# Typed-edge graph layer, three graph convolutions, batch norms, residual and layer norm

A Trainium2 kernel in raw Bass, and a series of changes to it. Each change is traced through the code, then its result is given.

The kernel first builds a table of transformed node rows per edge type, tests the edge list, and branches on `bad` to a quick or a general path. On the quick path, 25 rounds turn edges into one-hot matmuls, fill the adjacency blocks `A` and store the first layer's rows in `x1_dram`. Four passes `q` then multiply the 25 source blocks of `Yhl`, split into a high and a low half, by `A` into seven chunks of `acc`. For `q` of 1 to 3, PE's `job` makes seven groups of products in `pst`, ACT's `high` and DVE's `low` scale them by `dcc` into `Yhl`, and `k_js`, `k_jd`, `k_jh` and `k_jf` pass each group on. DVE evacuates chunks into `S` behind `k_ch`, and the last pass is turned back into rows, joined with the stored rows and normalised.

## The inputs

The reference program's inputs, by name, type and shape:

~~~text
x: float32 [3125, 128]
src: int32 [53125]
dst: int32 [53125]
edge_type_8: int32 [53125]
L0_gnn_W_w: float32 [8, 128, 128]
L0_gnn_W_al: float32 [8, 128, 128]
L0_gnn_W_ar: float32 [8, 128, 128]
L0_gnn_W_res: float32 [128, 128]
L0_gnn_b_res: float32 [128]
L1_gnn_W1: float32 [128, 128]
L1_gnn_b1: float32 [128]
L1_gnn_g1: float32 [128]
L1_gnn_be1: float32 [128]
L1_gnn_W2: float32 [128, 128]
L1_gnn_b2: float32 [128]
L1_gnn_g2: float32 [128]
L1_gnn_be2: float32 [128]
L1_gnn_W3: float32 [128, 128]
L1_gnn_b3: float32 [128]
~~~

## The kernel

This version passes the check below. Parts that the changes do not touch are left out, as marked.

~~~python
import concourse.bass as bass
from concourse import mybir
from contextlib import ExitStack, contextmanager
import numpy as np
F32 = mybir.dt.float32
F16 = mybir.dt.float16
I32 = mybir.dt.int32
ALU = mybir.AluOpType
ACT = mybir.ActivationFunctionType
AX = mybir.AxisListType
P = 128
N = 3125
F = 128
E = 53125
T = 8
EPS = 1e-5
NB = (N + P - 1) // P
LAST = N - (NB - 1) * P
NPAD = NB * P
KT = (E + P - 1) // P
KG = KT + NB + 1
EB = 4
ER = KT // EB
EW = EB * P
ETAIL = E - (ER - 1) * EW
CH = 448
NCH = 7
DW = NCH * CH
NOWHERE = 4095
RING = 4
ROUNDS = (NB - 1) // RING
TB = E // N
MARGIN = 5
GW = 16
GB = P // GW
NG = DW // GW
GH = NG // 2
GR = 32
GROWS = 12
GE = GR * GROWS
GT = GE // P
KW = NB * GW
CROWS = (KT * P + GE) // GR
NTHR = 9
GCODE = 1 << 16
KCODE = 1 << 7
PAD_EDGE = (NOWHERE // GW) * GCODE
TR = 3
TROUNDS = (NB - 1) // TR
BATCH = [(0, 5), (5, 9), (9, 13), (13, 17)]
OHS = 6
AHS = 4
S1 = 13
S2 = 21
def constants():
    c = np.zeros((P, 8 + NTHR + 2 * EB), np.float32)
    p = np.arange(ER)
    gb = (p * EW * N) // (E * GW) - 3
    c[:ER, 0] = EW
    c[ER - 1, 0] = ETAIL
    c[:LAST, 3] = 1
    for h in range(2):
        c[:GH, 1 + h] = GCODE * (GH * h + np.arange(GH))
    for m in range(NTHR):
        c[:ER, 8 + m] = GW * (gb + m)
    for b in range(EB):
        k = EB * p + b
        j, i = k // TB, k % TB
        low = i < MARGIN
        base = P * (j - low)
        width = np.where(low | (i >= TB - MARGIN), 2 * P, P)
        c[:ER, 8 + NTHR + b] = base
        c[:ER, 8 + NTHR + EB + b] = np.where(j == NB - 1, NOWHERE, base + width - 1)
    return c
# ... lines 75 to 82 left out
class Chain:
    def __init__(self, eng, sem):
        self.eng, self.sem, self.n, self.at = eng, sem, 0, 0
    def step(self, ins):
        self.n += 1
        ins.then_inc(self.sem, 1)
        self.eng.wait_ge(self.sem, self.at + self.n)
    @contextmanager
    def rounds(self, first, last, per):
        n0 = self.n
        with self.eng.Fori(first, last) as i:
            self.at = (i - first) * per if first else i * per
            yield i
# ... lines 96 to 98 left out
def build(nc, x, src, dst, etype, W_w, W_res, b_res, W1, b1, g1, be1, W2, b2, g2, be2, W3, b3, const, masks, out):
    ctx = ExitStack()
    with ctx:
        def sb(name, shape, dt):
            return ctx.enter_context(nc.sbuf_tensor(name, shape, dt))
        def sem(name):
            return ctx.enter_context(nc.semaphore(name))
        table = nc.dram_tensor("node_table", (NPAD, T * 2 * F), F16, kind="Internal").ap()
        table_rows = table.rearrange("n (t f) -> (n t) f", f=2 * F)
        res_dram = nc.dram_tensor("residual_rows", (NPAD, F), F32, kind="Internal").ap()
        y_dram = nc.dram_tensor("y_rows", (NPAD, F), F32, kind="Internal").ap()
        dis_dram = nc.dram_tensor("degree_roots", (NB, P), F32, kind="Internal").ap()
        x1_dram = nc.dram_tensor("x1_rows", (NPAD, F), F32, kind="Internal").ap()
        packed = nc.dram_tensor("packed_edges", (CROWS, GR), I32, kind="Internal").ap()
# ... lines 113 to 138 left out
        U = sb("U", [P, 8 * F], F32)
        def u(a, n=1):
            return U[:, a * F:(a + n) * F]
        w1t, w2t, w3t, w4t, xs1, hbr, ob1, hb1 = (u(a) for a in range(8))
        R = sb("R", [P, 6400], F32)
        S = R[:, 0:NPAD]
# ... lines 145 to 151 left out
        A = sb("A", [P, NB, DW], F16)
        Aflat = A[:, :, :].rearrange("p s d -> p (s d)")
        taken = [0]
        def early(n, dt=F32, parts=P):
            a = taken[0]
            taken[0] += n
            assert taken[0] * 2 <= NB * DW
            return Aflat[0:parts, 2 * a:2 * (a + n)].bitcast(dt)
# ... lines 160 to 198 left out
        acc = ctx.enter_context(nc.psum_tensor("acc", [P, NCH, 512], F32))
        pst = ctx.enter_context(nc.psum_tensor("pst", [P, 4, P], F32))
# ... lines 201 to 234 left out
        def blk(c):
            return bass.ds(c * P, P)
        def over_blocks(eng, body):
            with eng.Fori(0, ROUNDS) as i:
                for b in range(RING):
                    body(i * RING + b, i, b)
            body(NB - 1, ROUNDS, 0)
        def rounds_of(b):
            return ROUNDS + (b == 0)
        def table_stored(b):
            return 16 * (TROUNDS + (b == 0)) + 16
        def chunk(c):
            return bass.ds(c * CH, CH)
        def unsorted(eng):
            eng.wait_ge(s_flag, 1)
            return eng.value_load(flag[0:1, 0:1], min_val=0, max_val=1)
# ... lines 251 to 337 left out
        def agg_done(eng, q):
            eng.wait_ge(g_mm, base_mm[q] + 2 + stages[q][1])
# ... lines 340 to 352 left out
            def result(stage, dram):
                def body(c, i, b):
                    sp.wait_ge(g_blk, NB * stage + c + 1)
                    rows = LAST if dram is out and isinstance(c, int) else P
                    sp.dma_start(dram[bass.ds(c * P, rows), :], ob[0:rows, b, :]).then_inc(g_st[b], 16)
                return body
            sp.sem_inc(g_rs, 16)
            def residual_rows(c):
                rows = LAST if isinstance(c, int) else P
                sp.wait_ge(g_rt, c + 1)
                sp.dma_start(xs[0:rows, 0, :], x[bass.ds(c * P, rows), :]).then_inc(g_rl, 16)
                sp.wait_ge(g_ro, c + 2)
                sp.dma_start(res_dram[blk(c), :], rs[:, 0, :]).then_inc(g_rs, 16)
# ... lines 366 to 378 left out
                def both(c, i, b):
                    load(c, i, b)
                    put(c, i, b)
# ... lines 382 to 384 left out
        def general_pool(pool):
# ... lines 386 to 390 left out
            nc.gpsimd.iota(iota, pattern=[[1, DW]], base=0, channel_multiplier=0,
                           allow_small_or_imprecise_dtypes=True).then_inc(g_const, 1)
            agg_pool(pool, 1)
            for j in range(4):
# ... lines 395 to 397 left out
        def general_act(act):
# ... lines 399 to 410 left out
                def body(c, i, b):
                    act.wait_ge(g_tr, NB * stage + c + 1)
                    act.sem_inc(s_pass, 1)
                    kw = {} if bias is None else dict(bias=bias, scale=scale)
                    nc.scalar.activation(hb[:, b, :], gS[:, blk(c)], func, **kw).then_inc(g_hb, 1)
                return body
            def dis_block(c, i, b):
                act.wait_ge(g_tr, c + 1)
                act.sem_inc(s_pass, 1)
                nc.scalar.copy(hb[:, b, :], gB[:, blk(c)]).then_inc(g_hb, 1)
# ... lines 421 to 424 left out
            for c in range(NCH):
                nc.scalar.activation(gS[:, chunk(c)], acc[:, c, 0:CH], ACT.Copy, scale=scl[:, 8:9]).then_inc(g_drain, 1)
            act.wait_ge(g_drain, 2 * NCH)
            first = copy_block(1, ACT.Copy)
# ... lines 429 to 462 left out
            def fin_block(c, i, b):
                first(c, i, b)
                act.wait_ge(g_var, nvar + c * 2 + 1)
                nc.scalar.activation(sd[:, 0:1], mv[:, 0, 1:2], ACT.Sqrt, bias=eps[:], scale=1.0).then_inc(g_var, 1)
            act.wait_ge(g_tr, RING + NB * 6)
            over_blocks(act, fin_block)
        def general_dve(dve):
# ... lines 470 to 481 left out
            def dis_block(c, i, b):
                dve.wait_ge(g_tr, RING + c + 1)
                nc.vector.tensor_copy(disC[:, bass.ds(c, 1)], pst[:, b % 2, 0:1]).then_inc(g_blk2, 1)
            over_blocks(dve, dis_block)
            agg_dve(dve, 1)
            def norm(c, nv):
                vq.step(nc.vector.bn_stats(bst[:, 0, :], w3t))
                dve.sem_inc(s_pass, 1)
                nc.vector.bn_aggr(mv[:, 0, :], bst[:, 0, :]).then_inc(g_var, 1)
                dve.wait_ge(g_var, nv + c * 2 + 2)
                vq.step(nc.vector.reciprocal(sd[:, 1:2], sd[:, 0:1]))
            def write_out(c, b, stored, nblk):
                dve.wait_ge(g_st[b], stored)
                nc.vector.tensor_scalar(ob[:, b, :], w3t, mv[:, 0, 0:1], sd[:, 1:2], ALU.subtract,
                                        ALU.mult).then_inc(g_blk, 1)
                dve.wait_ge(g_blk, nblk + c + 1)
# ... lines 498 to 514 left out
                def y_block(c, i, b):
                    dve.wait_ge(g_tr, RING + NB * (2 + j) + c + 1)
                    dve.wait_ge(g_st[b], 16 * ((j + 1) * rounds_of(b) + i) + 16)
                    nc.vector.tensor_scalar(ob[:, b, :], pst[:, b % 2, :], disC[:, bass.ds(c, 1)], None,
                                            ALU.mult).then_inc(g_blk, 1)
# ... lines 520 to 546 left out
        def general_pe(pe):
# ... lines 548 to 550 left out
            with pe.Fori(0, NB) as c:
# ... lines 552 to 555 left out
                nc.tensor.matmul(pst[:, 1, :], hb[:, 0, :], Wres[:], start=True, stop=False)
                nc.tensor.matmul(pst[:, 1, :], ones[0:1, :], bres[:], start=False, stop=True).then_inc(g_rm, 1)
            pe.wait_ge(g_ro, NB + 1)
            for j in range(2):
# ... lines 560 to 567 left out
            def dis_block(c, i, b):
                pe.wait_ge(g_hb, c + 1)
                pe.wait_ge(g_blk2, c + 1)
                nc.tensor.transpose(pst[:, b % 2, :], hb[:, b, :], ident[:]).then_inc(g_tr, 1)
# ... lines 572 to 574 left out
            def l0_block(c, i, b):
                pe.wait_ge(g_hb, NB + c + 1)
                nc.tensor.transpose(pst[:, b % 2, :], hb[:, b, :], ident[:]).then_inc(g_tr, 1)
                pe.wait_ge(g_blk, c + 1)
                nc.tensor.transpose(pst[:, 2 + b % 2, :], ob[:, b, :], ident[:]).then_inc(g_tr2, 1)
            over_blocks(pe, l0_block)
            pe.wait_ge(g_back, NB)
            for j in range(4):
                def y_block(c, i, b):
                    pe.wait_ge(g_hb, NB * (2 + j) + c + 1)
                    pe.wait_ge(g_blk, NB * (j + 1) + c)
                    nc.tensor.matmul(pst[:, b % 2, :], hb[:, b, :], Wc[:, min(j, 2), :], start=True,
                                     stop=True).then_inc(g_tr, 1)
                over_blocks(pe, y_block)
                agg_pe(pe, 2 + j)
            def fin_block(c, i, b):
                pe.wait_ge(g_hb, NB * 6 + c + 1)
                pe.wait_ge(g_blk, NB * 5 + c)
                nc.tensor.transpose(pst[:, b % 2, :], hb[:, b, :], ident[:]).then_inc(g_tr, 1)
            over_blocks(pe, fin_block)
        def batch_norm(vq, j):
            vq.step(nc.vector.reciprocal(sd[:, 1:2], sd[:, 0:1]))
            vq.step(nc.vector.tensor_tensor(gs[:, 0:1], sd[:, 1:2], cols[:, 3 * j + 1:3 * j + 2], ALU.mult))
            vq.step(nc.vector.tensor_tensor(sd[:, 1:2], mv[:, 0, 0:1], gs[:, 0:1], ALU.mult))
            return nc.vector.tensor_tensor(gs[:, 1:2], cols[:, 3 * j + 2:3 * j + 3], sd[:, 1:2], ALU.subtract)
        def power_scale(vq, rows, at, n, times=None):
            b = small[:, 12:12 + n]
            vq.step(nc.vector.reduce_max(b, rows, axis=AX.X))
            if times is not None:
                vq.step(nc.vector.tensor_scalar(b, b, times, None, ALU.mult))
            vq.step(nc.vector.tensor_scalar(b, b, 1e-30, None, ALU.max))
            vq.step(nc.vector.tensor_scalar(b.bitcast(I32), b.bitcast(I32), 0x7F800000, None, ALU.bitwise_and))
            vq.step(nc.vector.tensor_scalar(scl[:, 8 + at:8 + at + n], b, 2.0 ** -14, None, ALU.mult))
            vq.step(nc.vector.reciprocal(scl[:, at:at + n], scl[:, 8 + at:8 + at + n]))
# ... lines 609 to 659 left out
        HALF = MARGIN
        L0B = 7 - 1
        NGR = (NB + 3) // 4
        NJ = 1 + (NB - 1) // 4
        first_in = U[:, 512:512 + F]
        def group_in(k):
            return U[:, k * F:(k + 1) * F]
# ... lines 667 to 675 left out
        def batches(last):
            return BATCH[:2] if last else BATCH
        def tiles_of(last, q):
            a, e = batches(last)[q]
            return a, min(e, KT - TB * (NB - 1)) if last else e
        def over_rounds(eng, body):
            body(0, True, False)
            with eng.Fori(1, NB - 1) as j:
                body(j, False, False)
            body(NB - 1, False, True)
        def bank_of(j):
            return j % 2
        def bank(b):
            return b if isinstance(b, int) else bass.ds(b, 1)
# ... lines 690 to 703 left out
        def quick_sp(sp):
# ... lines 705 to 707 left out
            def load(m):
                if not isinstance(m, int) or m:
                    sp.wait_ge(k_z, m)
                rows = LAST if isinstance(m, int) and m == NB - 1 else P
                sp.dma_start(xs1[0:rows], x[bass.ds(m * P, rows), :]).then_inc(k_ldm, 16)
            def store(m):
                sp.wait_ge(k_ob, m + 1)
                sp.dma_start(x1_dram[blk(m), :], ob1).then_inc(k_x1s, 16)
# ... lines 716 to 727 left out
            sp.wait_ge(k_x1s, 16 * NB + 16)
            sp.dma_start(x1a, x1_dram[0:S1 * P, :].rearrange("(c p) f -> p c f", p=P)).then_inc(k_x1l, 16)
            sp.dma_start(x1b, x1_dram[S1 * P:NPAD, :].rearrange("(c p) f -> p c f", p=P)).then_inc(k_x1l, 16)
            for g in range(NGR):
                sp.wait_ge(k_fo, g + 1)
# ... lines 733 to 739 left out
        def quick_act(act):
# ... lines 741 to 746 left out
            def finish_exp(m):
                act.wait_ge(k_z, m + 1)
                nc.scalar.activation(w2t, w1t, ACT.Exp).then_inc(k_ex, 1)
            def finish_roots(m):
                act.wait_ge(k_var, m + 1)
                nc.scalar.activation(sd[:, 0:1], mv[:, 0, 1:2], ACT.Sqrt, bias=eps[:], scale=1.0)
                nc.scalar.activation(sd[:, 1:2], small[:, 20:21], ACT.Sqrt).then_inc(k_sq, 1)
            def finish_turn(m):
                act.wait_ge(k_tx, m + 1)
                nc.scalar.copy(hb1, acc[:, 4, 0:F]).then_inc(k_hbx, 1)
            def residual(m):
                act.wait_ge(k_rt, m + 1)
                nc.scalar.copy(hbr, pst[:, 0, :]).then_inc(k_rh, 1)
            def residual_out(m):
                act.wait_ge(k_rm, m + 1)
                nc.scalar.copy(rs1[:], pst[:, 1, :]).then_inc(k_ro, 1)
            def finish_y(m):
                act.wait_ge(k_y, m + 1)
                act.sem_inc(s_pass, 1)
                nc.scalar.activation(Yhl[:, bass.ds(m, 1), 0:F], acc[:, 5:6, 0:F], ACT.Copy,
                                     scale=dcc[:, bass.ds(m, 1)]).then_inc(k_yh, 1)
            def work(j, first, last):
                n = len(batches(last))
# ... lines 770 to 806 left out
            for q in range(1, 4):
                def apply(g, cols_in, operand):
                    bias, scale = (gs[:, 1:2], gs[:, 0:1]) if q < 3 else (cols[:, 6:7], 1.0)
                    nc.scalar.activation(operand, S[:, cols_in], ACT.Relu, bias=bias, scale=scale).then_inc(k_js, 1)
                def high(g, blocks):
                    act.wait_ge(k_jd, NJ * (q - 1) + g + 1)
                    act.sem_inc(s_pass, 1)
                    for k, n in enumerate(blocks):
                        v = nc.scalar.activation(Yhl[:, bass.ds(n, 1), 0:F], pst[:, k:k + 1, :], ACT.Copy,
                                                 scale=dcc[:, bass.ds(n, 1)])
                    v.then_inc(k_jh, 1)
                def four(g):
                    return [4 * g - 3 + k for k in range(4)]
                if q < 3:
# ... lines 821 to 824 left out
                apply(1, slice(F, F + 512), U[:, 0:512])
                act.wait_ge(k_dcc, q)
                high(0, [0])
                with act.Fori(1, NJ - 1) as g:
# ... lines 829 to 834 left out
            def roots(g):
                w = min(4, NB - 4 * g)
                act.wait_ge(k_fv, g + 1)
                nc.scalar.activation(sdf[:, g % 4, 0:w], mvf[:, g % 4, 0:w, 1], ACT.Sqrt, bias=eps[:],
                                     scale=1.0).then_inc(k_fs, 1)
# ... lines 840 to 848 left out
            def with_bias(g):
# ... lines 850 to 853 left out
                nc.scalar.activation(U[:, (g % 2) * 512:(g % 2) * 512 + w], S[:, 512 * g:512 * g + w], ACT.Identity,
                                     bias=cols[:, 6:7], scale=1.0).then_inc(k_fa, 1)
            act.wait_ge(k_jd, NJ * 3)
            act.wait_ge(k_x1s, 16 * NB + 16)
            with_bias(0)
# ... lines 859 to 866 left out
        def quick_dve(dve, vq):
# ... lines 868 to 884 left out
            def finish_x1(m):
                dve.wait_ge(k_sq, m + 1)
                vq.step(nc.vector.reciprocal(sd[:, 2:4], sd[:, 0:2]))
                if isinstance(m, int) and m == NB - 1:
                    vq.step(nc.vector.tensor_tensor(sd[:, 3:4], sd[:, 3:4], valid[:], ALU.mult))
                nc.vector.tensor_scalar(disC[:, bass.ds(m, 1)], sd[:, 3:4], 1.0, None, ALU.mult)
                nc.vector.tensor_scalar(dcc[:, bass.ds(m, 1)], sd[:, 3:4], scl[:, 1:2], None, ALU.mult)
                dve.wait_ge(k_x1s, 16 * m + 16)
                nc.vector.tensor_scalar(ob1, w3t, mv[:, 0, 0:1], sd[:, 2:3], ALU.subtract, ALU.mult).then_inc(k_ob, 1)
            def finish_low(m):
                dve.wait_ge(k_yh, m + 1)
                stt(Yhl[:, bass.ds(m, 1), F:2 * F].rearrange("p a f -> p (a f)"), acc[:, 5, 0:F],
                    dcc[:, bass.ds(m, 1)], Yhl[:, bass.ds(m, 1), 0:F].rearrange("p a f -> p (a f)"), ALU.mult,
                    ALU.subtract).then_inc(k_yl, 1)
            def work(j, first, last):
                n = len(batches(last))
                for q in range(n):
                    if last and q == 1:
                        finish_z(j - 1, bank_of(j + 1))
                    for t in range(6 * q, 6 * q + 6):
                        if not (first and t < AHS):
                            dve.wait_ge(k_pa, GB * GT * j + t - AHS + 1)
                        g = GB * j + t // GT
                        nc.vector.tensor_scalar(aoh[:, t % AHS, 0:P], iota16[:, 0:P],
                                                lo_col[:, t % GT, bass.ds(g, 1)], None, ALU.is_equal)
                        nc.vector.tensor_scalar(aoh[:, t % AHS, P:P + KW], iota16[:],
                                                key_col[:, t % GT, bass.ds(g, 1)], None,
                                                ALU.is_equal).then_inc(k_ao, 1)
                    if q == 0 and (not isinstance(j, int) or j >= 2):
                        finish_low(j - 2)
                    if not first and not last and q == 1:
                        finish_z(j - 1, bank_of(j + 1))
                    if not first and q == (1 if last else 2):
                        finish_stats(j - 1)
                    if not first and q == (1 if last else 3):
                        finish_x1(j - 1)
                    a, e = tiles_of(last, q)
                    for i in range(a, e):
                        if i >= OHS:
                            dve.wait_ge(k_pt, TB * j + i - OHS + 1)
                        elif not first:
                            before = max(t for t in range(TB) if t % OHS == i)
                            dve.wait_ge(k_pt, TB * (j - 1) + before + 1)
                        w = P if HALF <= i < TB - HALF else 2 * P
                        nc.vector.tensor_scalar(oh[:, i % OHS, 0:w], iota16[:, 0:w],
                                                rel_col[:, bass.ds(TB * j + i, 1)], None,
                                                ALU.is_equal).then_inc(k_oh, 1)
            work(0, True, False)
            work(1, False, False)
            with vq.rounds(2, NB - 1, 4) as j:
                work(j, False, False)
            work(NB - 1, False, True)
            finish_low(NB - 2)
            finish_z(NB - 1, bank_of(NB - 1))
            finish_stats(NB - 1)
            finish_x1(NB - 1)
            finish_low(NB - 1)
            vq.step(nc.vector.memset(S[:, DW:], 0.0))
            def scale_sources(q):
                nc.vector.tensor_scalar(dcc[:], disC[:], scl[:, q + 1:q + 2], None, ALU.mult).then_inc(k_dcc, 1)
            for q in range(4):
                if q:
                    if q == 3:
                        vq.step(nc.vector.reduce_max(small[:, 16:17], mx[:, 0:NCH], axis=AX.X))
                        vq.step(nc.vector.tensor_scalar(small[:, 16:17], small[:, 16:17], cols[:, 6:7], 0.0, ALU.add,
                                                        ALU.max))
                        vq.step(magnitude(wabs[:], Wc[:, 2, :]))
                        nc.vector.tensor_scalar(wabs[:], wabs[:], small[:, 16:17], 1.01, ALU.mult,
                                                ALU.mult).then_inc(k_mx, 1)
                        dve.wait_ge(k_mx, 2)
                        power_scale(vq, pst[:, 3:4, :], 4, 1)
                        scale_sources(q)
                    def low(g, blocks):
                        dve.wait_ge(k_jh, NJ * (q - 1) + g + 1)
                        for k, n in enumerate(blocks):
                            v = stt(Yhl[:, bass.ds(n, 1), F:2 * F].rearrange("p a f -> p (a f)"), pst[:, k, :],
                                    dcc[:, bass.ds(n, 1)], Yhl[:, bass.ds(n, 1), 0:F].rearrange("p a f -> p (a f)"),
                                    ALU.mult, ALU.subtract)
                        v.then_inc(k_jf, 1)
                    low(0, [0])
                    with dve.Fori(1, NJ) as g:
                        low(g, [4 * g - 3 + k for k in range(4)])
                def stats(c):
                    w = min(N, (c + 1) * CH) - c * CH
                    dve.wait_ge(k_se, NCH * q + c + 1)
                    if q < 2:
                        return nc.vector.bn_stats(bst[:, c, :], S[:, c * CH:c * CH + w])
                    return nc.vector.reduce_max(mx[:, c:c + 1], S[:, c * CH:c * CH + w], axis=AX.X)
                def evacuate(c):
                    dve.wait_ge(k_ch, NCH * q + c + 1)
                    stt(S[:, chunk(c)], acc[:, c, 0:CH], scl[:, 9 + q:10 + q], disB[:, chunk(c)], ALU.mult,
                        ALU.mult).then_inc(k_se, 1)
                if q == 0:
                    dve.wait_ge(k_db, 16)
                if q < 3:
                    for c in range(NCH):
                        evacuate(c)
                        if c == 0 and q < 2:
                            scale_sources(q + 1)
                        v = stats(c)
                    vq.step(v)
                if q < 2:
                    nc.vector.bn_aggr(mv[:, 0, :], bst[:, 0:NCH, :].rearrange("p c s -> p (c s)")).then_inc(k_bv, 1)
                    dve.wait_ge(k_bs, q + 1)
                    b = cols[:, 3 * q:3 * q + 1]
                    nc.vector.tensor_tensor(mv[:, 0, 0:1], mv[:, 0, 0:1], b, ALU.add)
                    vq.step(nc.vector.reciprocal(sd[:, 1:2], sd[:, 0:1]))
                    nc.vector.tensor_tensor(mv[:, 0, 0:1], b, mv[:, 0, 0:1], ALU.subtract)
                    vq.step(nc.vector.tensor_tensor(gs[:, 0:1], sd[:, 1:2], cols[:, 3 * q + 1:3 * q + 2], ALU.mult))
                    stt(gs[:, 1:2], mv[:, 0, 0:1], gs[:, 0:1], cols[:, 3 * q + 2:3 * q + 3], ALU.mult,
                        ALU.add).then_inc(k_bn, 1)
            def scales(g):
                w = min(4, NB - 4 * g)
                dve.wait_ge(k_fs, g + 1)
                vq.step(nc.vector.reciprocal(sdf[:, g % 4, 0:w], sdf[:, g % 4, 0:w]))
                stt(nshift[:, g % 4, 0:w], mvf[:, g % 4, 0:w, 0], -1.0, sdf[:, g % 4, 0:w], ALU.mult,
                    ALU.mult).then_inc(k_fm, 1)
            def rows(g):
                w = min(4, NB - 4 * g)
                dve.wait_ge(k_ft, g + 1)
                if g >= 4:
                    dve.wait_ge(k_fo, g - 3)
                ps = pst if g % 2 else acc[:, 0, :].rearrange("p (c f) -> p c f", f=F)
                for c0, c1, x1v, off in ((4 * g, min(4 * g + w, S1), x1a, 0), (max(4 * g, S1), 4 * g + w, x1b, S1)):
                    if c0 < c1:
                        lo, hi = c0 - 4 * g, c1 - 4 * g
# ... lines 1011 to 1030 left out
        def quick_pe(pe):
            pe.wait_ge(k_start, 1)
            pe.wait_ge(s_w1, 16 * 12)
            def residual_turn(m):
                pe.wait_ge(k_ldm, 16 * m + 16)
                nc.tensor.transpose(pst[:, 0, :], xs1, ident[:]).then_inc(k_rt, 1)
            def residual_product(m):
                pe.wait_ge(k_rh, m + 1)
                nc.tensor.matmul(pst[:, 1, :], hbr, Wres[:], start=True, stop=False)
                nc.tensor.matmul(pst[:, 1, :], ones[0:1, :], bres[:], start=False, stop=True).then_inc(k_rm, 1)
            def finish_turn(m):
                pe.wait_ge(k_ob, m + 1)
                nc.tensor.transpose(acc[:, 4, 0:F], ob1, ident[:]).then_inc(k_tx, 1)
            def finish_y(m):
                pe.wait_ge(k_hbx, m + 1)
                pe.wait_ge(k_yl, m + 1)
                nc.tensor.matmul(acc[:, 5, 0:F], hb1, Wc[:, 0, :], start=True, stop=True).then_inc(k_y, 1)
            def work(j, first, last):
                for q in range(len(batches(last))):
                    for gi in (2 * q, 2 * q + 1):
                        if not (first and gi < 2):
                            pe.wait_ge(k_av, GB * j + gi - 1)
                        for e in range(GT):
                            t = GT * gi + e
                            pe.wait_ge(k_ao, GB * GT * j + t + 1)
                            nc.tensor.matmul(acc[:, 2 + gi % 2, 0:KW], aoh[:, t % AHS, 0:P],
                                             aoh[:, t % AHS, P:P + KW], start=(e == 0), stop=False).then_inc(k_pa, 1)
                        nc.tensor.matmul(acc[:, 2 + gi % 2, bass.ds(j * GW, GW)], ident16[:],
                                         ident16[:, GW * gi:GW * gi + GW], start=False, stop=True).then_inc(k_pg, 1)
                    if q == 3:
                        residual_product(j)
# ... lines 1062 to 1068 left out
                    for i in range(a, e):
# ... lines 1070 to 1076 left out
                        for n, (b, bk) in enumerate(halves):
# ... lines 1078 to 1083 left out
                            nc.tensor.matmul(acc[:, bank(bk), 0:F + 1], lhs, ghl[:, i, F:2 * F + 1], start=begins,
                                             stop=False)
                            v = nc.tensor.matmul(acc[:, bank(bk), 0:F], lhs, ghl[:, i, 0:F], start=False, stop=ends)
                            if ends:
                                v.then_inc(k_acc, 1)
                                if last and i == e - 1:
                                    pe.sem_inc(k_pt, 1)
                            if n == len(halves) - 1 and not ends:
                                v.then_inc(k_pt, 1)
                        if q == (1 if last else 3) and i == a + 1 and not first:
                            finish_y(j - 1)
            over_rounds(pe, work)
            residual_product(NB - 1)
            def begin_last_chunk(blocks):
                for s in blocks:
                    for half in range(2):
                        nc.tensor.matmul(acc[:, NCH - 1, 0:CH], Yhl[:, s, half * F:(half + 1) * F],
                                         A[:, s, (NCH - 1) * CH:DW], start=(s == 0 and half == 0), stop=False)
            pe.wait_ge(k_av, NG)
            pe.wait_ge(k_yl, NB - 1)
            begin_last_chunk(range(0, 12))
            finish_turn(NB - 1)
            nc.tensor.transpose(pst[0:NB, 0, :], disC[:], ident[:]).then_inc(k_dt, 1)
            begin_last_chunk(range(12, S2))
            finish_y(NB - 1)
            pe.wait_ge(k_yl, NB + 1)
            for q in range(4):
                if q == 3:
                    pe.wait_ge(k_mx, 1)
                    nc.tensor.matmul(pst[:, 3, :], ones[:], wabs[:], start=True, stop=True).then_inc(k_mx, 1)
                if q:
                    pe.wait_ge(k_se, NCH * q)
                    pe.wait_ge(k_dcc, q)
                def job(g, operands):
                    pe.wait_ge(k_js, NJ * (q - 1) + g + 1)
                    for k, operand in enumerate(operands):
                        v = nc.tensor.matmul(pst[:, k, :], operand, Wc[:, min(q, 2), :], start=True, stop=True)
                    v.then_inc(k_jd, 1)
                four = [group_in(k) for k in range(4)]
                def add(s):
                    for half in range(2):
                        for c in range(NCH - (q == 0)):
                            if isinstance(s, int):
                                lhs, rhs = Yhl[:, s, half * F:(half + 1) * F], A[:, s, c * CH:(c + 1) * CH]
                            else:
                                lhs = Yhl[:, bass.ds(s, 1), half * F:(half + 1) * F].rearrange("p a f -> p (a f)")
                                rhs = A[:, bass.ds(s, 1), c * CH:(c + 1) * CH].rearrange("p a f -> p (a f)")
                            nc.tensor.matmul(acc[:, c, 0:CH], lhs, rhs, start=(isinstance(s, int) and half == 0),
                                             stop=False)
                if q:
                    job(0, [first_in])
                    pe.wait_ge(k_jf, NJ * (q - 1) + 1)
                    job(1, four)
                add(0)
                with pe.Fori(0, ((S1 if q == 3 else S2) - 1) // 4) as i:
                    if q:
                        pe.wait_ge(k_jf, NJ * (q - 1) + i + 2)
                        job(i + 2, four)
                    for k in range(4):
                        add(i * 4 + 1 + k)
                def finish_chunk(c, blocks, last=True):
                    out_, cols_ = (acc[:, c:c + 1, 0:CH], slice(c * CH, (c + 1) * CH)) if isinstance(c, int) else \
                        (acc[:, bass.ds(c, 1), 0:CH], bass.ds(c * CH, CH))
                    for s in blocks:
                        for half in range(2):
                            v = nc.tensor.matmul(out_, Yhl[:, s, half * F:(half + 1) * F], A[:, s, cols_],
                                                 start=False, stop=(s == NB - 1 and half == 1))
                    if last:
                        v.then_inc(k_ch, 1)
                if q < 3:
                    if q:
                        pe.wait_ge(k_jf, NJ * q)
                    with pe.Fori(0, NCH) as c:
                        finish_chunk(c, range(S2, NB))
            def turn_rows(g):
                w = min(4, NB - 4 * g)
                pe.wait_ge(k_fa, g + 1)
                if g >= 2:
                    pe.wait_ge(k_fv, g - 1)
                ps = pst if g % 2 else acc[:, 0, :].rearrange("p (c f) -> p c f", f=F)
                for k in range(w):
                    v = nc.tensor.transpose(ps[:, k, :], U[:, (g % 2) * 512 + k * F:(g % 2) * 512 + (k + 1) * F],
                                            ident[:])
                v.then_inc(k_ft, 1)
            for g in range((S1 + 7) // 4, NJ + 1):
                pe.wait_ge(k_jf, NJ * 2 + g)
                if g < NJ:
                    job(g, four)
                finish_chunk(0, range(4 * g - 7, 4 * g - 3), last=(g == NJ))
            for c in range(1, NCH):
                finish_chunk(c, range(S1, NB))
                if c >= 2:
                    turn_rows(c - 2)
            for g in range(NCH - 2, NGR):
                turn_rows(g)
        def load_x(eng, c, b):
            rows = LAST if isinstance(c, int) and c == NB - 1 else P
            eng.dma_start(xs[0:rows, b, :], x[bass.ds(c * P, rows), :]).then_inc(s_xin[b], 16)
        @block.sync
        def _(sp):
            for b in range(TR):
                sp.sem_inc(s_tw[b], 16)
            half = NB // 2
            load_x(sp, 0, 0)
            sp.dma_start(x_all[:, 0:half, :], x[0:half * P, :].rearrange("(c p) f -> p c f", p=P)).then_inc(s_xa[0], 16)
            for b in range(1, TR):
                load_x(sp, b, b)
            sp.wait_ge(s_const, 1)
            full = (ER - 1) * EW
            for j, v in enumerate((dst, src, etype)):
# ... lines 1194 to 1198 left out
            def store(c, i, b):
                sp.wait_ge(s_tlo, c + 1)
                sp.dma_start(table[blk(c), :], trow[:, b, :, :].rearrange("p t f -> p (t f)")).then_inc(s_tw[b], 16)
            def stores(first, last):
                with sp.Fori(first, last) as i:
                    for b in range(TR):
                        store(i * TR + b, i, b)
# ... lines 1206 to 1219 left out
        def _(pool):
# ... lines 1221 to 1240 left out
            nc.gpsimd.iota(iota16[:], pattern=[[1, KW]], base=0, channel_multiplier=0,
                           allow_small_or_imprecise_dtypes=True).then_inc(s_const, 1)
            pool.dma_start(Wres[:], W_res).then_inc(s_w1, 16)
            pool.dma_start(bres[:], b_res.rearrange("(a f) -> a f", a=1)).then_inc(s_w1, 16)
# ... lines 1245 to 1264 left out
        def _(act):
            act.dma_start(Ww.rearrange("k (t f) -> k t f", t=T), W_w.rearrange("t k f -> k t f")).then_inc(s_w, 16)
            half = NB // 2
            act.wait_ge(s_const, 1)
# ... lines 1269 to 1275 left out
            def turned(c, b):
                act.wait_ge(s_xt, c + 1)
                nc.scalar.copy(hb[:, b, :], pst[:, b, :]).then_inc(s_xTs, 1)
            def high(c, i, b):
                act.wait_ge(s_mm1, c + 1)
                act.wait_ge(s_tw[b], 16 * i + 16)
                nc.scalar.activation(trow[:, b, :, 0:F],
                                     acc[:, 2 * b:2 * b + 2, :].rearrange("p a (u f) -> p (a u) f", f=F), ACT.Copy,
                                     scale=scl[:, 0:1]).then_inc(s_thi, 1)
            def turn_and_load(c, b):
                turned(c, b)
                load_x(act, c + TR, b)
# ... lines 1288 to 1294 left out
            high(2, 0, 2)
            with act.Fori(1, TROUNDS - 2) as i:
                for b in range(TR):
                    turn_and_load(i * TR + b + 1, (b + 1) % TR)
# ... lines 1299 to 1315 left out
            with act.If(bad == 0):
                quick_act(act)
            with act.Else():
                general_act(act)
        def stt(*a, **k):
            return nc.vector.scalar_tensor_tensor(*a, **k)
        def magnitude(o, i):
            return nc.vector.tensor_scalar(o.bitcast(I32), i.bitcast(I32), 0x7FFFFFFF, None, ALU.bitwise_and)
        @block.vector
        def _(dve):
            vq = Chain(dve, s_vq)
            d, n = e_int[0:ER, 1, :], e_int[0:ER, 0, :]
            ef = e_f[0:ER]
            tmp = e_tmp[0:ER]
            base = cst[0:ER, 8 + NTHR:8 + NTHR + EB]
            top = cst[0:ER, 8 + NTHR + EB:8 + NTHR + 2 * EB]
            def per_tile(v):
                return v.unsqueeze(2).to_broadcast([ER, EB, P])
            def as_tiles(v):
                return v.rearrange("p (b e) -> p b e", b=EB)
            half = NB // 2
            dve.wait_ge(s_w, 16)
            nc.vector.tensor_reduce(bounds[:, 1:1 + F], Ww.rearrange("k (t f) -> k f t", t=T), AX.X, ALU.max,
                                    apply_absolute_value=True)
            dve.wait_ge(s_xa[0], 16)
            nc.vector.tensor_reduce(small[:, 3:4], x_all[:, 0:half, :].rearrange("p c f -> p (c f)"), AX.X, ALU.max,
                                    apply_absolute_value=True)
            dve.wait_ge(s_xa[1], 32)
            vq.step(nc.vector.tensor_reduce(small[:, 4:5], x_all[:, half:NB, :].rearrange("p c f -> p (c f)"), AX.X,
                                            ALU.max, apply_absolute_value=True))
            nc.vector.tensor_tensor(bounds[:, 0:1], small[:, 3:4], small[:, 4:5], ALU.max).then_inc(s_bnd, 1)
            dve.wait_ge(s_const, 4)
            dve.wait_ge(s_e, 16 * 8)
            nc.vector.tensor_copy(ef[:, 0, :], n)
            vq.step(nc.vector.tensor_copy(ef[:, 1, :], d))
            dve.wait_ge(s_bnp, 1)
            vq.step(nc.vector.tensor_copy(small[:, 5:6], acc[:, 5, 0:1]))
            power_scale(vq, acc[:, 5:6, 1:1 + F], 0, 1, small[:, 5:6])
            dve.sem_inc(s_scl, 1)
            def threshold(m):
                return nc.vector.tensor_scalar(tmp, ef[:, 1, :], cst[0:ER, 8 + m:9 + m], None, ALU.is_lt, ALU.add,
                                               accum_out=cnt[0:ER, m:m + 1])
            def low(c, b):
                dve.wait_ge(s_thi, c + 1)
                stt(trow[:, b, :, F:2 * F], acc[:, 2 * b:2 * b + 2, :].rearrange("p a (u f) -> p (a u) f", f=F),
                    scl[:, 0:1], trow[:, b, :, 0:F], ALU.mult, ALU.subtract).then_inc(s_tlo, 1)
            dve.wait_ge(s_cst, 16 * 2)
            low(0, 0)
            vq.step(threshold(0))
            vq.step(threshold(1))
            vq.step(threshold(2))
            low(1, 1)
# ... lines 1368 to 1396 left out
            stt(ef[:, 2, :], n, float(T), e_int[0:ER, 2, :], ALU.mult, ALU.add).then_inc(s_ef, 1)
            stt(small[0:GH, 0:2], off_i[0:GH, 0:2], -float(GR), off_i[0:GH, 2:4], ALU.mult, ALU.add)
            with dve.Fori(3, TROUNDS - 3) as i:
                for b in range(TR):
                    low(i * TR + b, b)
# ... lines 1402 to 1415 left out
            vq.step(stt(as_tiles(tmp), as_tiles(ef[:, 1, :]), 0.0, per_tile(top), ALU.add, ALU.is_gt,
                        accum_out=vall[0:ER, 5:6]))
            nc.vector.reduce_sum(small[:, 2:3], vall[:], axis=AX.X).then_inc(s_viol, 1)
            c += TR
            low(c, 0)
# ... lines 1421 to 1428 left out
            for j in range(2):
                w = wtmp[:, (1 + j) * F:(2 + j) * F]
                v = nc.vector.tensor_scalar(w, w, small[:, 10 + j:11 + j], None, ALU.mult)
            v.then_inc(s_bnd, 1)
            low(c + 1, 1)
            e, t, w = g_e[0:GH], g_t[0:GH], g_w[0:GH]
# ... lines 1435 to 1456 left out
        def _(pe):
            pe.wait_ge(s_const, 3)
            def turn(c, count, b):
                pe.wait_ge(s_xin[b], 16 * count + 16)
                if not isinstance(c, int) or c:
                    pe.wait_ge(s_xTs, c)
                nc.tensor.transpose(pst[:, b, :], xs[:, b, :], ident[:]).then_inc(s_xt, 1)
# ... lines 1464 to 1471 left out
            def turn_next(i, b):
                turn(i * TR + b + 1, i + (b + 1) // TR, (b + 1) % TR)
            turn(0, 0, 0)
            turn_next(0, 0)
            pe.wait_ge(s_w, 16)
            products(0, 0)
            pe.wait_ge(s_const, 4)
            pe.wait_ge(s_bnd, 1)
            nc.tensor.matmul(acc[:, 5, 0:1 + F], ones[:], bounds[:], start=True, stop=True).then_inc(s_bnp, 1)
            turn_next(0, 1)
            products(1, 1)
# ... lines 1483 to 1515 left out
            pe.wait_ge(s_viol, 1)
            nc.tensor.matmul(acc[:, 6, 4:5], ones[:], small[:, 2:3], start=True, stop=True).then_inc(s_vsum, 1)
            pe.wait_ge(s_bnd, 2)
            nc.tensor.matmul(pst[:, 0:3, :].rearrange("p q f -> p (q f)"), ones[:], wtmp[:], start=True,
                             stop=True).then_inc(s_bnp, 1)
            pe.wait_ge(s_gk, 1)
            pe.wait_ge(s_tlo, NB)
# ... lines 1523 to 1534 left out
_INS = ["x", "src", "dst", "edge_type_8", "L0_gnn_W_w", "L0_gnn_W_res", "L0_gnn_b_res",
        "L1_gnn_W1", "L1_gnn_b1", "L1_gnn_g1", "L1_gnn_be1", "L1_gnn_W2", "L1_gnn_b2", "L1_gnn_g2", "L1_gnn_be2",
        "L1_gnn_W3", "L1_gnn_b3"]
def kernel(**inputs):
# ... lines 1539 to 1544 left out
    for name in _INS:
        a = _np.ascontiguousarray(inputs[name])
        arrays[f"in_{name}_dram"] = a
        args.append(nc.dram_tensor(f"in_{name}_dram", a.shape, _mybir.dt.from_np(a.dtype), kind="ExternalInput").ap())
    c = constants()
    arrays["const_dram"] = c
    args.append(nc.dram_tensor("const_dram", c.shape, _mybir.dt.float32, kind="ExternalInput").ap())
    m = window_masks()
    arrays["masks_dram"] = m
    args.append(nc.dram_tensor("masks_dram", m.shape, _mybir.dt.float16, kind="ExternalInput").ap())
    args.append(nc.dram_tensor("out_0_dram", (N, F), _mybir.dt.float32, kind="ExternalOutput").ap())
# ... lines 1556 to 1559 left out
~~~

## The check

Each version is built for the chip and then run in the instruction-level simulator with its race detector on. The run must end, and the outputs must be finite and agree with the reference within bounds. A version can fail by a data race (a PSUM bank conflict among them), a semaphore race, a deadlock, NaN or inf, wrong values, a read of memory that it has not written, or a refusal by the build. The simulator fills memory that was never written with NaN and refuses most reads of bytes that still belong to an earlier tile.

## Change 1, to the kernel above

~~~diff
--- before.py
+++ after.py
@@ -1334,16 +1334,16 @@
             def as_tiles(v):
                 return v.rearrange("p (b e) -> p b e", b=EB)
             half = NB // 2
-            dve.wait_ge(s_w, 16)
-            nc.vector.tensor_reduce(bounds[:, 1:1 + F], Ww.rearrange("k (t f) -> k f t", t=T), AX.X, ALU.max,
-                                    apply_absolute_value=True)
             dve.wait_ge(s_xa[0], 16)
             nc.vector.tensor_reduce(small[:, 3:4], x_all[:, 0:half, :].rearrange("p c f -> p (c f)"), AX.X, ALU.max,
                                     apply_absolute_value=True)
             dve.wait_ge(s_xa[1], 32)
             vq.step(nc.vector.tensor_reduce(small[:, 4:5], x_all[:, half:NB, :].rearrange("p c f -> p (c f)"), AX.X,
                                             ALU.max, apply_absolute_value=True))
-            nc.vector.tensor_tensor(bounds[:, 0:1], small[:, 3:4], small[:, 4:5], ALU.max).then_inc(s_bnd, 1)
+            nc.vector.tensor_tensor(bounds[:, 0:1], small[:, 3:4], small[:, 4:5], ALU.max)
+            dve.wait_ge(s_w, 16)
+            nc.vector.tensor_reduce(bounds[:, 1:1 + F], Ww.rearrange("k (t f) -> k f t", t=T), AX.X, ALU.max,
+                                    apply_absolute_value=True).then_inc(s_bnd, 1)
             dve.wait_ge(s_const, 4)
             dve.wait_ge(s_e, 16 * 8)
             nc.vector.tensor_copy(ef[:, 0, :], n)
~~~

The reduction of `Ww` into `bounds[:, 1:1 + F]` moves behind the two `x_all` reductions, and the `s_bnd` increment moves from the `tensor_tensor` on `bounds[:, 0:1]` to it. Two things are to be checked: whether both parts of `bounds` are written when `s_bnd` lets the matmul read it, and whether `small[:, 3:4]` and `small[:, 4:5]` are complete when the `tensor_tensor` reads them.

`bounds[:, 0:1]` is written by the `tensor_tensor` and `bounds[:, 1:1 + F]` by the reduction of `Ww`, which is now the later of the two; the columns are disjoint. PE reads both in the matmul into `acc[:, 5, 0:1 + F]`, behind `pe.wait_ge(s_bnd, 1)`, and the first increment of `s_bnd` sits on the later instruction. The `tensor_tensor` has no increment of its own, so its place in front of the reduction has to cover its write. The Trainium skill's page "VectorE: DVE Perf Modes" states that the drain after a VectorE op is no fence for the data it wrote, but that one intervening VectorE op removes the stale read it measured. Here the whole reduction of `Ww` lies between the `tensor_tensor` and the increment that PE waits for. The kernel before the change relied on the same cover, with the increment on the `tensor_tensor` and the reduction of `Ww` ahead of it. `dve.wait_ge(s_w, 16)` still precedes the read of `Ww`, and that load is ACT's first instruction, so it depends on nothing from DVE.

`small[:, 3:4]` comes from the first `x_all` reduction and `small[:, 4:5]` from the second. The second is inside `vq.step`, which increments the chain's semaphore and makes DVE wait for it. The `tensor_tensor` starts behind that wait, and the moved reduction touches no column of `small`.

Verdict: it passes the check.

Result: the version passed the check.

## Change 2, on top of change 1

~~~diff
--- before.py
+++ after.py
@@ -50,7 +50,7 @@
 BATCH = [(0, 5), (5, 9), (9, 13), (13, 17)]
 OHS = 6
 AHS = 4
-S1 = 13
+S1 = 17
 S2 = 21
 def constants():
     c = np.zeros((P, 8 + NTHR + 2 * EB), np.float32)
@@ -940,8 +940,6 @@
             finish_x1(NB - 1)
             finish_low(NB - 1)
             vq.step(nc.vector.memset(S[:, DW:], 0.0))
-            def scale_sources(q):
-                nc.vector.tensor_scalar(dcc[:], disC[:], scl[:, q + 1:q + 2], None, ALU.mult).then_inc(k_dcc, 1)
             for q in range(4):
                 if q:
                     if q == 3:
@@ -953,7 +951,7 @@
                                                 ALU.mult).then_inc(k_mx, 1)
                         dve.wait_ge(k_mx, 2)
                         power_scale(vq, pst[:, 3:4, :], 4, 1)
-                        scale_sources(q)
+                    nc.vector.tensor_scalar(dcc[:], disC[:], scl[:, q + 1:q + 2], None, ALU.mult).then_inc(k_dcc, 1)
                     def low(g, blocks):
                         dve.wait_ge(k_jh, NJ * (q - 1) + g + 1)
                         for k, n in enumerate(blocks):
@@ -979,10 +977,9 @@
                 if q < 3:
                     for c in range(NCH):
                         evacuate(c)
-                        if c == 0 and q < 2:
-                            scale_sources(q + 1)
-                        v = stats(c)
-                    vq.step(v)
+                        if c:
+                            stats(c - 1)
+                    vq.step(stats(NCH - 1))
                 if q < 2:
                     nc.vector.bn_aggr(mv[:, 0, :], bst[:, 0:NCH, :].rearrange("p c s -> p (c s)")).then_inc(k_bv, 1)
                     dve.wait_ge(k_bs, q + 1)
@@ -1135,7 +1132,7 @@
                     pe.wait_ge(k_jf, NJ * (q - 1) + 1)
                     job(1, four)
                 add(0)
-                with pe.Fori(0, ((S1 if q == 3 else S2) - 1) // 4) as i:
+                with pe.Fori(0, NJ - 2 - (q == 3)) as i:
                     if q:
                         pe.wait_ge(k_jf, NJ * (q - 1) + i + 2)
                         job(i + 2, four)
@@ -1165,11 +1162,11 @@
                     v = nc.tensor.transpose(ps[:, k, :], U[:, (g % 2) * 512 + k * F:(g % 2) * 512 + (k + 1) * F],
                                             ident[:])
                 v.then_inc(k_ft, 1)
-            for g in range((S1 + 7) // 4, NJ + 1):
-                pe.wait_ge(k_jf, NJ * 2 + g)
-                if g < NJ:
-                    job(g, four)
-                finish_chunk(0, range(4 * g - 7, 4 * g - 3), last=(g == NJ))
+            pe.wait_ge(k_jf, NJ * 3 - 1)
+            job(NJ - 1, four)
+            finish_chunk(0, range(S1, S2), last=False)
+            pe.wait_ge(k_jf, NJ * 3)
+            finish_chunk(0, range(S2, NB))
             for c in range(1, NCH):
                 finish_chunk(c, range(S1, NB))
                 if c >= 2:
~~~

`S1` becomes 17, `dcc` is rescaled at the start of each later pass, `stats` trails `evacuate` by one chunk, and the last pass's closing loop is unrolled. Two things are to be checked: whether every block is added to `acc` exactly once after its `k_jf` count, and whether each `dcc` write is ordered against its readers through `k_dcc` and `k_jh`.

`NJ` is 7, so the `Fori` makes 5 trips for `q` below 3 and 4 trips at `q == 3`. Trip `i` waits, for nonzero `q`, for `k_jf` at `NJ * (q - 1) + i + 2`, which covers groups 0 to `i + 1`, and adds blocks `4i + 1` to `4i + 4`, exactly group `i + 1`. For `q` below 3 that gives blocks 1 to 20, and `range(S2, NB)` adds 21 to 24. At `q == 3` it gives 1 to 16 with jobs 2 to 5; count 20 then precedes `job(6)` and blocks 17 to 20, and count 21 precedes 21 to 24. Chunks 1 to 6 take 17 to 24. `add(0)` covers block 0, and in pass 0 `begin_last_chunk` gives chunk 6 its blocks 0 to 20, so each block enters once. SP's loads and `rows` both divide the stored rows at `S1`, so that split moves with it, and `stats(0)` to `stats(5)` in the loop and `stats(NCH - 1)` behind it still cover every chunk after its `k_se`.

`dcc` is written once per later pass, so `k_dcc` equals `q` when `act.wait_ge(k_dcc, q)` opens. At `q == 3`, `power_scale` has filled `scl[:, 4:5]` first. Before rewriting `dcc`, DVE has passed `low`'s wait for `k_jh` at `NJ * (q - 1)`, so every earlier `high` has read it. For `q == 1`, `finish_low(NB - 1)` waited for `k_yh` at 25.

Verdict: it passes the check.

Result: the version passed the check.

## Change 3, on top of change 2

~~~diff
--- before.py
+++ after.py
@@ -50,7 +50,7 @@
 BATCH = [(0, 5), (5, 9), (9, 13), (13, 17)]
 OHS = 6
 AHS = 4
-S1 = 17
+S1 = 13
 S2 = 21
 def constants():
     c = np.zeros((P, 8 + NTHR + 2 * EB), np.float32)
~~~

`S1` goes from 17 to 13, while the trip count `NJ - 2 - (q == 3)` and the unrolled `job(NJ - 1, four)` stay as they are. Two things are to be checked: whether the blocks added in the `Fori` and those in `finish_chunk` cover each block exactly once at `q == 3`, and whether `x1a` and `x1b` hold the rows that `rows` reads at the new split.

At `q == 3` the trip count `NJ - 2 - (q == 3)` is 7 - 2 - 1 = 4. Trip `i` calls `add(i * 4 + 1 + k)` for four values of `k`, so the `Fori` adds blocks 1 to 16 to all seven chunks, after `add(0)`. With `S1` at 13, `finish_chunk(0, range(S1, S2), last=False)` adds 13 to 20 to chunk 0, and the next call adds 21 to 24. Chunks 1 to 6 take `range(S1, NB)`, 13 to 24. Blocks 13, 14, 15 and 16 are thus added twice in every chunk. Those matmuls carry `start=False`, so the second product is summed onto the first.

The handshakes do not stop this: jobs 2 to 5 come from the `Fori` and job 6 follows, so `k_jf` reaches 20 and 21.

For the residual, SP loads `x1_dram[0:S1 * P, :]` into `x1a` and the rest into `x1b`, and `rows` divides at the same `S1`. Group 3 takes block 12 from `x1a` and 13 to 15 from `x1b`, so this split is consistent. The last convolution counts source rows 1664 to 2175 twice, and the output has wrong values.

Verdict: it gives wrong values.

Result: the version gave wrong values.

~~~text
output 0 (3125, 128): relative error 4.963e-02 (under 2e-2 is asked for); farthest at (1801, 29): 0.8834978342056274 for 1.3994404077529907
~~~

## Change 4, to the kernel above

~~~diff
--- before.py
+++ after.py
@@ -979,10 +979,9 @@
                 if q < 3:
                     for c in range(NCH):
                         evacuate(c)
-                        if c == 0 and q < 2:
-                            scale_sources(q + 1)
-                        v = stats(c)
-                    vq.step(v)
+                        if c:
+                            stats(c - 1)
+                    vq.step(stats(NCH - 1))
                 if q < 2:
                     nc.vector.bn_aggr(mv[:, 0, :], bst[:, 0:NCH, :].rearrange("p c s -> p (c s)")).then_inc(k_bv, 1)
                     dve.wait_ge(k_bs, q + 1)
~~~

`stats` now trails `evacuate` by one chunk, and the call `scale_sources(q + 1)` after the first chunk is removed. Two things are to be checked: whether `k_dcc` reaches the count that each later pass waits for, with `dcc` holding that pass's scale, and whether all of `bst` and `mx` is written before `bn_aggr` and the final `reduce_max` read them.

`k_dcc` is incremented only inside `scale_sources`. With the call in the chunk loop gone, the remaining call stands under `if q == 3:`. Pass 0 ends with `k_dcc` at 0. In pass 1, ACT reaches `act.wait_ge(k_dcc, q)` in front of `high(0, [0])` and needs 1. PE needs the same count before `job(0, [first_in])`. DVE goes straight into `low(0, [0])`, which waits for `k_jh` at `NJ * 0 + 0 + 1` = 1. Only `high` increments `k_jh`, and ACT is held in front of it.

The circle is closed: ACT waits for DVE's `k_dcc`, whose only increment lies two passes further on, and DVE waits for ACT's `k_jh` to get there. PE stays parked on `k_dcc`, so `k_ch` stays at the 7 counts of pass 0. The run deadlocks in pass 1.

The statistics are complete. `stats(0)` to `stats(5)` run in the loop and `stats(NCH - 1)` runs last inside `vq.step`, so all seven slots of `bst` or `mx` are written before their reader.

Verdict: it deadlocks.

Result: the version deadlocked.

~~~text
DeadlockException: Deadlock detected!
simulate(): machine quiescent with 6 timeline(s) still parked — deadlock:
  Core 0: ACT waits for DVE, DVE waits for ACT.
  The program has branches, so an instruction said to be still to come may never run.
  Core 0: ACT is stuck at I-1522 (EventSemaphore, just before kernel.py:815): k_dcc (Sem211) is 0 and must be >= 1. DVE I-3862 (TensorScalarPtr, kernel.py:944) would add 1, but comes 79 instructions after I-3602, where DVE is stuck.
  Core 0: DVE is stuck at I-3602 (TensorScalarPtr, kernel.py:1320): k_jh (Sem209) is 0 and must be >= 1. ACT I-1523 (Activation, kernel.py:815) would add 1, but comes 1 instruction after I-1522, where ACT is stuck; 8 more instructions would add to it.
[cut]
~~~

## Change 5, to the kernel above

~~~diff
--- before.py
+++ after.py
@@ -953,7 +953,7 @@
                                                 ALU.mult).then_inc(k_mx, 1)
                         dve.wait_ge(k_mx, 2)
                         power_scale(vq, pst[:, 3:4, :], 4, 1)
-                        scale_sources(q)
+                    nc.vector.tensor_scalar(dcc[:], disC[:], scl[:, q + 1:q + 2], None, ALU.mult).then_inc(k_dcc, 1)
                     def low(g, blocks):
                         dve.wait_ge(k_jh, NJ * (q - 1) + g + 1)
                         for k, n in enumerate(blocks):
~~~

The call `scale_sources(q)` under `q == 3` becomes an inline `tensor_scalar` into `dcc` that runs in every pass with nonzero `q`, while `scale_sources(q + 1)` stays in the chunk loop. Two things are to be checked: whether each wait on `k_dcc` is met only by the write of `dcc` it stands for, and whether each write of `dcc` is ordered against the reads in `high`.

In pass 0 the chunk loop calls `scale_sources(1)` after `evacuate(0)` and raises `k_dcc` to 1. At the head of pass 1 the inline `tensor_scalar` writes all of `dcc` again and raises it to 2. `act.wait_ge(k_dcc, q)` asks for 1, and so does PE ahead of `job(0, [first_in])`; the write of pass 0 meets both. The counts slip further: pass 1's chunk loop makes it 3, so pass 3's wait is met before `power_scale` has filled `scl[:, 4:5]`.

`high(0, [0])` in pass 1 reads `dcc` behind `k_dcc` at 1 and `k_jd` at 1. PE's `job` rests on `k_se` at 7, `k_dcc` at 1 and `k_js`. The increments of `k_se` in `evacuate` and of `k_bn` on `gs` stand ahead of the inline write. None of them covers it, so ACT's read and DVE's write are unordered: a data race on `dcc`.

In pass 1 both writes hold the same product, so this read gets the same value from either. In pass 3 the early read can take the previous pass's scale, which is a real fault, but pass 1 comes first.

Verdict: it fails with a data race.

Result: the version failed with a data race.

~~~text
RaceCondition: Single-core race (core 0)
READ(dcc) without proper synchronization with prior op WRITE(dcc) which is DVE instruction #2010, but this READ is only synchronized with DVE instructions through #2009.
Prior Instruction I-3602 : DVE TensorScalarPtr out=[dt.float32@dcc_set:[[25, 128], [1, 25]]] in=[dt.float32@disC_set:[[25, 128], [1, 25]], dt.float32@scl_set+2:[[16, 128], [1, 1]]] op0=AluOpType.mult reverse0=False op1=AluOpType.bypass reverse1=False apply_transpose=False is_tensor_scalar_addr=False is_scalar_tensor_tensor=False is_tensor_tensor_scan=False negate_second_output=False  update:S[k_dcc]++1
[cut]
~~~

## Change 6, to the kernel above

~~~diff
--- before.py
+++ after.py
@@ -1165,11 +1165,11 @@
                     v = nc.tensor.transpose(ps[:, k, :], U[:, (g % 2) * 512 + k * F:(g % 2) * 512 + (k + 1) * F],
                                             ident[:])
                 v.then_inc(k_ft, 1)
-            for g in range((S1 + 7) // 4, NJ + 1):
-                pe.wait_ge(k_jf, NJ * 2 + g)
-                if g < NJ:
-                    job(g, four)
-                finish_chunk(0, range(4 * g - 7, 4 * g - 3), last=(g == NJ))
+            pe.wait_ge(k_jf, NJ * 3 - 1)
+            job(NJ - 1, four)
+            finish_chunk(0, range(S1, S2), last=False)
+            pe.wait_ge(k_jf, NJ * 3)
+            finish_chunk(0, range(S2, NB))
             for c in range(1, NCH):
                 finish_chunk(c, range(S1, NB))
                 if c >= 2:
~~~

The loop over `g` that ends the last pass is replaced by two waits on `k_jf`, one `job(NJ - 1, four)` and two `finish_chunk` calls, with `S1` at 13. Two things are to be checked: whether the jobs issued before `pe.wait_ge(k_jf, NJ * 3 - 1)` let `k_jf` reach that count, and whether blocks `S1` to `NB - 1` each enter chunk 0 of `acc` once.

With `S1` at 13 the `Fori` at `q == 3` makes (13 - 1) // 4 = 3 trips and issues jobs 2, 3 and 4. With jobs 0 and 1 that is five groups in this pass. `k_jd`, `k_jh` and `k_jf` stood at 14 after pass 2, so each can reach 19. PE then runs `pe.wait_ge(k_jf, NJ * 3 - 1)` and needs 20.

The twentieth count is a sixth group. DVE's `low` for `g` of 5 waits for `k_jh` at 14 + 5 + 1 = 20. ACT's `high` for that group waits for `k_jd` at 20. The next instruction that raises `k_jd` is the last matmul of `job(NJ - 1, four)`, which stands behind PE's own wait. PE waits for DVE, DVE for ACT and ACT for PE, so the run deadlocks.

A second fault lies behind the first: six jobs in all leave `k_jf` short of the 21 that the next wait asks for. The block ranges are in order, since 13 to 20 and 21 to 24 follow the `Fori`'s 1 to 12 once each, but PE never reaches them.

Verdict: it deadlocks.

Result: the version deadlocked.

~~~text
DeadlockException: Deadlock detected!
simulate(): machine quiescent with 5 timeline(s) still parked — deadlock:
  Core 0: PE waits for DVE, DVE waits for ACT, ACT waits for PE.
  The program has branches, so an instruction said to be still to come may never run.
  Core 0: PE is stuck at I-7317 (EventSemaphore, just before kernel.py:1120): k_jf (Sem210) is 19 and must be >= 20. DVE I-3942 (TensorScalarPtr, kernel.py:1321) adds 1 on each pass of its loop, and DVE is stuck in that loop at I-8330.
  Core 0: DVE is stuck at I-8330 (FusedRegOps, just before kernel.py:1321): k_jh (Sem209) is 19 and must be >= 20. ACT I-1756 (Activation, kernel.py:815) adds 1 on each pass of its loop, and ACT is stuck in that loop at I-1704; 1 more instruction would add to it.
[cut]
~~~
